# A change to a kernel

A Trainium2 kernel in raw Bass. Each change is traced through the code before it is run; then its result is given, and at the end why.

## The inputs

From the reference program:

~~~python
kernel_name = 'mk_recurrent_d1_jaxref_r4_699e76'
~~~

The reference program's inputs, by name, type and shape:

~~~text
L0_attn_x: float32 [4, 512, 512]
L0_attn_wq: float32 [2048, 512]
L0_attn_wk: float32 [512, 512]
L0_attn_wv: float32 [512, 512]
L0_attn_wo: float32 [512, 2048]
L0_ffn_gate_w: float32 [512, 1536]
L0_ffn_up_w: float32 [512, 1536]
L0_ffn_down_w: float32 [1536, 512]
L0_ffn_gate_scale: float32 [1536]
L0_ffn_up_scale: float32 [1536]
L0_ffn_down_scale: float32 [512]
~~~

## The kernel

This version passes the check below. Parts that the changes do not touch are left out, as marked.

~~~python
from contextlib import ExitStack
import concourse.bass as bass
from concourse import mybir
F32 = mybir.dt.float32
F32R = mybir.dt.float32r
I32 = mybir.dt.int32
ALU = mybir.AluOpType
ACT = mybir.ActivationFunctionType
P = 128
NB, S, D = 4, 512, 512
H, HKV, DH = 16, 4, 128
FF = 1536
EPS = 1e-5
KT = D // P
TT = S // P
MT = FF // P
NG = HKV
HG = H // HKV
PT = 1 + HG
ROT = DH // 2
HALF = S // 2
BLOCKS = [(2, 0, 2, 2, 2), (2, 2, 2, 2, 2), (3, 0, HG, 3, 1), (0, 0, HG, 1, 1), (1, 0, HG, 1, 1), (0, 0, HG, 0, 1)]
NBL = len(BLOCKS)
OTILES = [(slice(0, 2), slice(HALF, S)), (slice(2, 4), slice(HALF, S)),
          (slice(0, HG), slice(P, 2 * P)), (slice(0, HG), slice(0, P))]
ODONE = [2, 2, 4, 5]
OF_BLOCK = [0, 1, None, 2, 2, 3]
NOT = len(OTILES)
LAG = 3
VD = HALF // P
QD = HG // 2
SC = QD
NEL = SC + NBL
SRING = 5
HEAD = 3
RRING = 3
FLAG = 2
FRING = 3
PARTS = 3
XRING = 6
ORDER = [1, 2, 3, 0]
LGROUPS = [(0, 2), (2, 4), (4, 8), (8, 12), (12, 16)]
SLABS = 2
WRING = 3
WHOLE = PARTS * KT * P
GU = 2 * KT * P
PIECES = ([(m, c * KT * P, (c + 1) * KT * P) for c0, c1 in ((0, 2), (2, PARTS)) for m in range(SLABS) for c in range(c0, c1)]
          + [(m, 0, WHOLE) for m in range(SLABS, MT)])
NPIECES = len(PIECES)
UNITS = [(s, m) for m in range(MT) for s in (0, 1)] + [(s, m) for s in (2, 3) for m in range(MT)]
NU = len(UNITS)
UNIT = {sm: u for u, sm in enumerate(UNITS)}
TRING = 3
QK = 1 + HG
VT_AT = {(2, m): 2 * TT + m for m in range(TT)} | {(3, m): 3 * TT + m for m in range(TT)}
NV = NB * TT
VSLOT = 2
VFIRST = 4
SPILL = 4
LND = 4
DECAY_JOBS = [(2, 0), (2, 1), (0, 0), (0, 1), (1, 0), (1, 1), (3, 0), (3, 1)]
REFETCH = {2: 0, 3: 1, 4: 0, 5: 1}
VD_AT = {}
for x, t in enumerate((1, 3, 5, 7, 9, 11, 13, 15)):
    for half in range(2):
        VD_AT[2 + (t + half) // MT, (t + half) % MT] = (x, half)
AW_FROM = 6
EXP_MASK = 0x7F800000
F8_SCALE = 1.5 * 2.0**20
F8_FLOOR = 1.5 * 2.0**14
def attention_mlp_kernel(nc, x_nat, x_t, attn_w, wv_tab, out_w, mlp_w, scales, rope_tab, decay_tab, q_decay_tab,
                         k_decay_tab, ident_in, out):
    ctx = ExitStack()
    with ctx:
        sem = lambda name: ctx.enter_context(nc.semaphore(name))
        def sb(name, shape, dt=F32, scope=ctx):
            return scope.enter_context(nc.sbuf_tensor(name, shape, dt))
        v_dram = nc.dram_tensor("v_split", (NB, NG, P, 2, TT, DH), F32, kind="Internal").ap()
        vd_dram = nc.dram_tensor("v_decayed", (NB, NG, P, VD, 2, S), F32, kind="Internal").ap()
        xn_dram = nc.dram_tensor("xn_split", (NB, P, 2, KT, S), F32, kind="Internal").ap()
        g_dram = nc.dram_tensor("mlp_gate", (KT, P, NB * S), F32, kind="Internal").ap()
# ... lines 82 to 125 left out
        rot1 = sb("rot1", [P, RRING, S])
# ... lines 127 to 138 left out
        ow = sb("ow", [P, 2, HG, D], F32R)
        o_r = sb("o_r", [P, 2, HG, S], F32R)
        acc = sb("acc", [P, NB, KT, S])
        fin = stage_all[:].rearrange("p (u t) s -> p u t s", t=2)
        bank = [ctx.enter_context(nc.psum_tensor(f"bank{i}", [P, 512], F32)) for i in range(8)]
# ... lines 144 to 146 left out
        o_ps = [bank[3], bank[6], bank[7], bank[3]]
        inter_ps = o_ps[0:2]
        proj_ps = [bank[4], bank[5], bank[0], bank[1], bank[2]]
        out_ps = [bank[4], bank[6], bank[5], bank[4]]
        def st_bank(n):
            return bank[7] if is_first(n) else bank[3]
        tail_ps = [[bank[5], bank[0], bank[4], bank[1]], [bank[2], bank[6], bank[7], bank[5]]]
        TAIL = [(half, u) for half in (1, 0) for u in range(KT)]
        def tail_in(u):
            return tail_sb[:, :, u, :]
        def proj_bank(n, tile):
            return ([bank[4], bank[5], bank[6], bank[4], bank[5]] if is_first(n) else proj_ps)[tile]
        kt_ps = bank[7]
        def v_bank(v):
            return bank[4 + v] if v < TT else bank[v - TT] if v < 2 * TT else bank[7]
        def v_slot(v):
            return v_first[v % VFIRST // 2][:, v % 2] if v < 2 * TT else vs[:, v % VSLOT]
        def v_ring(v):
            return (v % VFIRST, v // VFIRST) if v < 2 * TT else (VFIRST + v % VSLOT, (v - 2 * TT) // VSLOT)
        def xn_of(s):
            return xn12[:, s - 1] if s in (1, 2) else xn0[:]
# ... lines 168 to 173 left out
        fin_ld = [sem(f"fin_ld{u}") for u in range(KT)]
        stored = [sem(f"stored{u}") for u in range(KT)]
        tail_ld = [sem(f"tail_ld{u}") for u in range(KT)]; tail_stored = sem("tail_stored")
# ... lines 177 to 195 left out
        fin_p = sem("fin_p"); fin_d = sem("fin_d")
        tail_out = sem("tail_out"); tail_acc = sem("tail_acc"); tail_p = sem("tail_p"); tail_d = sem("tail_d")
        block = ctx.enter_context(nc.Block())
        def ln_ps(i):
            return bank[i % TT] if i < 2 * TT else bank[7]
        def ready(m, down=False):
            if m < SLABS:
                return 2 * SLABS + m + 1 if down else 2 * m + 2
            return PARTS * SLABS + 2 * (m - SLABS) + (2 if down else 1)
        def slot(e):
            return (e + VD) % SRING
        def prior(n, e):
            return n * NEL + (e - SRING + 1 if e >= SRING else e + SRING - NEL + 1 if e < NEL - SRING else e - NEL + 1)
        def run_steps(eng, step):
            def group(g, final):
                step(g * NB, g, 0, start=True, final=final)
                with eng.Fori(1, NB - 1) as b:
                    step(b + g * NB, g, b, final=final)
                step(g * NB + (NB - 1), g, NB - 1, edge=not final, final=final, last=final)
            group(0, False)
            with eng.Fori(1, NG - 1) as g:
                group(g, False)
            group(NG - 1, True)
        @block.sync
        def _(sp):
            def load_x(i):
                if i >= XRING:
                    sp.wait_ge(ln_t, i - XRING + 1)
                sp.dma_start(stage[:, i % XRING, :], x_nat[ORDER[i // TT], :, i % TT, :]).then_inc(x_in[i % XRING], 16)
            def load_piece(q):
                m, c0, c1 = PIECES[q]
                sp.dma_start(wst[:, m, c0:c1], mlp_w[m, :, c0:c1]).then_inc(w_first[q], 16)
            def load_w(m):
                if m >= WRING:
                    sp.wait_ge(w_ready, ready(m - WRING, down=True))
                sp.dma_start(wst[:, m % WRING, :], mlp_w[m]).then_inc(w_in[m % WRING], 16)
            def spill_xn(s):
                sp.wait_ge(ln_lo, TT * (s + 1))
                sp.dma_start(xn_dram[ORDER[s]], xn_of(s).bitcast(F32)).then_inc(xn_out0 if s == 0 else xn_out, 16)
            def spill_last(i):
                a, k = i // 2, i % 2 * 2
                sp.wait_ge(ln_lo, NB * TT)
                sp.dma_start(xn_dram[ORDER[NB - 1], :, a, k:k + 2, :], xn0[:, a, k:k + 2, :].bitcast(F32)).then_inc(xn_out, 16)
            def store_gates(s):
                for d in range(KT):
                    sp.wait_ge(gate_d, s * KT + d + 1)
                    sp.dma_start(g_dram[d, :, bass.ts(ORDER[s], S)], gout[:, d, :]).then_inc(gate_out, 16)
            def load_decay(g):
                sp.dma_start(decay[:], decay_tab[g]).then_inc(decay_in, 16)
                sp.dma_start(q_decay[:], q_decay_tab[g]).then_inc(decay_in, 16)
            def load_aw(g):
                sp.dma_start(stage[:, 0:PT, :], attn_w[g]).then_inc(aw_in, 16)
            def store_v(v):
                s, j = divmod(v, TT)
                sp.wait_ge(v_lo, v + 1)
                for part in range(2):
                    sp.dma_start(v_dram[ORDER[s], :, :, part, j, :].rearrange("g p e -> p g e"),
                                 v_slot(v)[:, part]).then_inc(v_out[v_ring(v)[0]], 16)
            def fetch_v(x):
                s, j = DECAY_JOBS[x]
                r = REFETCH[x]
                if x == 2:
                    for i in range(VFIRST):
                        sp.wait_ge(v_out[i], 32 * (2 * TT // VFIRST))
                sp.wait_ge(v_out[VFIRST + r], 32 * (TT // VSLOT))
                if x >= 4:
                    sp.wait_ge(raw_d, x - 1)
                for part in range(2):
                    sp.dma_start(vs[:, r, part], v_dram[ORDER[s], :, :, part, j, :].rearrange("g p e -> p g e")).then_inc(v_back[r], 16)
            def store_vd(x, half):
                s, j = DECAY_JOBS[x]
                for g in (2 * half, 2 * half + 1):
                    y = NG * x + g
                    sp.wait_ge(vd_lo, y + 1)
                    sp.dma_start(vd_dram[ORDER[s], g, :, j], vd_split[:, y % 2].bitcast(F32)).then_inc(vd_out[y % 2], 16)
# ... lines 271 to 327 left out
            def load_v(b, g):
                sp.dma_start(v_r[:].bitcast(F32), v_dram[b, g]).then_inc(v_in, 16)
            def load_vd(b, g):
                sp.dma_start(vd_r[:].bitcast(F32), vd_dram[b, g]).then_inc(vd_in, 16)
# ... lines 332 to 335 left out
            def load_xn(n, b):
                sp.wait_ge(proj_d, n * PT + PT)
                sp.dma_start(xn0[:].bitcast(F32), xn_dram[b]).then_inc(xn_in, 16)
            def load_fin(b, u):
                if b >= 1:
                    sp.wait_ge(stored[u], 16 * b)
                sp.dma_start(fin[:, u, 0, :], x_t[u, :, bass.ts(b, S)]).then_inc(fin_ld[u], 16)
                sp.dma_start(fin[:, u, 1, :], g_dram[u, :, bass.ts(b, S)]).then_inc(fin_ld[u], 16)
            def store_fin(b, u):
                sp.wait_ge(fin_d, b * KT + u + 1)
                sp.dma_start(out[u, :, bass.ts(b, S)], fin[:, u, 0, :]).then_inc(stored[u], 16)
            def group(g, final):
                for b in range(NB):
# ... lines 349 to 369 left out
                        load_v((b + 1) % NB, g + (b + 1) // NB)
                    if final and b < NB - 1:
                        store_fin(b, 0)
                    if not (final and b >= NB - 2):
                        load_xn(n + 1, (b + 2) % NB)
                    if final and b < NB - 1:
                        if b == NB - 2:
                            load_tail(0)
                        for u in range(1, KT):
                            store_fin(b, u)
                            if b < NB - 2:
                                load_fin(b + 1, u - 1)
                            else:
                                load_tail(u)
                        if b < NB - 2:
                            load_fin(b + 1, KT - 1)
            def load_tail(u):
                tokens = slice((NB - 1) * S, NB * S)
                if u == 0:
                    sp.wait_ge(proj_d, NG * NB * PT)
                sp.dma_start(tail_in(u)[:, 0, :], x_t[u, :, tokens]).then_inc(tail_ld[u], 16)
                sp.dma_start(tail_in(u)[:, 1, :], g_dram[u, :, tokens]).then_inc(tail_ld[u], 16)
            def last_stores():
                for k, (half, u) in enumerate(TAIL):
                    sp.wait_ge(tail_d, k + 1)
                    sp.dma_start(out[u, :, bass.ts((NB - 1) * 2 + half, HALF)],
                                 tail_in(u)[:, 0, bass.ts(half, HALF)]).then_inc(tail_stored, 16)
            load_xn(0, 1)
            store_gates(3)
            with sp.Fori(0, NG - 1) as g:
                group(g, False)
            group(NG - 1, True)
            last_stores()
            for u in range(KT):
                sp.wait_ge(stored[u], 16 * (NB - 1))
            sp.wait_ge(tail_stored, 16 * len(TAIL))
        @block.scalar
        def _(act):
            def norm(i):
                act.wait_ge(rstd_d, i // TT + 2)
                act.activation(stage[:, i % XRING, :], stage[:, i % XRING, :], ACT.Identity,
                               bias=nmr[:, i:i + 1], scale=rstd[:, i:i + 1]).then_inc(normed, 1)
            def norm_hi(i):
                s, j = divmod(i, TT)
                act.wait_ge(ln_t, i + 1)
                if i == 3 * TT:
                    act.wait_ge(xn_out0, 16)
                act.copy(xn_of(s)[:, 0, :, bass.ts(j, P)],
                         ln_ps(i)[:].rearrange("p (k c) -> p k c", k=KT)).then_inc(ln_hi, 1)
            def w_floor(q):
                m, c0, c1 = PIECES[q]
                act.wait_ge(k_exp, q + 1)
                act.activation(mag[:, c0:c1], mag[:, c0:c1], ACT.Relu, bias=floor_b[:],
                               scale=F8_SCALE).then_inc(k_made, 1)
            def silu_gate(s, m):
                u = UNIT[s, m]
                act.wait_ge(gu_done, 2 * u + 1)
                if s == 0 and m >= 2:
                    act.wait_ge(f_lo, m - 1)
                elif s >= 2:
                    act.wait_ge(f_lo, (s - 1) * MT + m + 1)
                if s == 1 and m in (KT, KT + 2):
                    act.wait_ge(v_out[2 + (m - KT) // 2], 32 * (2 * TT // VFIRST))
                dst = fz0[:, m % 2, :] if s == 0 else f_all[:, m, :]
                act.activation(dst, gu_ps[(2 * u) % 3][:], ACT.Silu, scale=scale_sb[:, m:m + 1]).then_inc(silu_d, 1)
            def fuse_hi(e):
                s, m = divmod(e, MT)
                act.wait_ge(f_d, UNIT[s, m] + 1)
                if e >= FRING:
                    act.wait_ge(down_d, e - FRING + 1)
                src = fz0[:, m % 2, :] if s == 0 else f_all[:, m, :]
                act.copy(fsplit[:, e % FRING, 0, :], src).then_inc(f_hi, 1)
            def gates(s):
                act.wait_ge(down_d, s * MT + MT)
                if s >= 1:
                    act.wait_ge(gate_out, s * (16 * KT))
                for d in range(KT):
                    act.activation(gout[:, d, :], down_ps[d][:], ACT.Silu,
                                   scale=scale_sb[:, 2 * MT + d:2 * MT + d + 1]).then_inc(gate_d, 1)
            def aw_split_hi(g, t):
                act.wait_ge(aw_in, g * 16 + 16)
                act.copy(aw[:, 0, t, :, :], stage[:, t, :]).then_inc(aw_hi, 1)
            def wv_split_hi(k):
                act.wait_ge(wv_in[k], 16)
                act.copy(wv[:, 0, k, :], wv_raw[:, k, :]).then_inc(wv_hi, 1)
# ... lines 455 to 466 left out
            def vd_round(x, half):
                for g in (2 * half, 2 * half + 1):
                    y = NG * x + g
                    act.wait_ge(vd_m, y + 1)
                    if y >= 2:
                        act.wait_ge(vd_out[y % 2], 16 * (y // 2))
                    act.copy(vd_split[:, y % 2, 0, :], vd_sb[:, y % 2, :]).then_inc(vd_hi, 1)
# ... lines 474 to 539 left out
            def ow_split_hi(g, h):
                act.wait_ge(ow_in, g * 16 + 16)
                if h == 0:
                    act.wait_ge(out_d, g * (NB * KT) + KT)
                act.copy(ow[:, 0, h, :], stage[:, h, :]).then_inc(ow_hi, 1)
            def qk_round(n, r):
                first = is_first(n)
                act.wait_ge(qk_sum, n * QK + r + 1)
                if not first:
                    act.wait_ge(score_d, n * NBL)
                dst = k_r[:, 0, :] if r == 0 else q_r[:, 0, r - 1, :]
                act.copy(dst, rot1[:, r % RRING, :]).then_inc(qk_hi, 1)
            def turn(n, r):
                first = is_first(n)
                ps = proj_bank(n, r)
                act.wait_ge(proj_d, n * PT + r + 1)
                if r >= RRING:
                    act.wait_ge(qk_sum, n * QK + r - RRING + 1)
                elif r == 0 and not first:
                    act.wait_ge(qk_sum, n * QK)
                act.copy(rot2[0:ROT, r % RRING, :], ps[ROT:, :])
                act.copy(rot2[ROT:, r % RRING, :], ps[0:ROT, :]).then_inc(turned, 1)
            def kn_round(n):
                act.wait_ge(kt_d, n + 1)
                act.copy(kn_r[:, 0, :, :], kt_ps[:, 0:HALF].rearrange("p (t e) -> p t e", t=VD)).then_inc(kn_hi, 1)
            def st_round(n):
                act.wait_ge(state_d, n + 1)
                act.copy(st_r[:, 0, :, :], st_bank(n)[:].rearrange("p (h e) -> p h e", h=HG)).then_inc(st_hi, 1)
            def decayed_round(n, e):
                if e < SC:
                    act.wait_ge(q_decayed, n * HG + 2 * e + 2)
                else:
                    act.wait_ge(decayed, n * NBL + e - SC + 1)
                if e >= SRING:
                    act.wait_ge(d_used, prior(n, e))
                else:
                    if_later(n, lambda: act.wait_ge(d_used, prior(n, e)))
                act.copy(d_r[:, slot(e), 0, :], d_sb[:, slot(e), :]).then_inc(d_hi, 1)
            def projections(n, beside={}):
                for other in beside.get(0, ()):
                    other()
                for r in range(1, QK):
                    for other in beside.get(r, ()):
                        other()
                    turn(n, r)
                    qk_round(n, r - 1)
                    for other in beside.get(-r, ()):
                        other()
                    if r == 2:
                        kn_round(n)
                for other in beside.get(QK, ()):
                    other()
                decayed_round(n, 0)
                qk_round(n, QK - 1)
                decayed_round(n, 1)
                for other in beside.get("state", ()):
                    other()
                st_round(n)
            def o_round(n, i):
                act.wait_ge(d_used, n * NEL + SC + ODONE[i] + 1)
                if i == 0:
                    act.wait_ge(out_d, n * KT + KT)
                hs, qs = OTILES[i]
                act.copy(o_r[:, 0, hs, qs], o_ps[i][:].rearrange("p (h c) -> p h c", h=hs.stop - hs.start)).then_inc(o_hi, 1)
            def step(n, g, b, start=False, edge=False, final=False, last=False):
                for t in range(HEAD, NBL):
                    decayed_round(n, SC + t)
                    if edge and t == HEAD:
                        aw_split_hi(g + 1, 0)
                for i in range(2):
                    o_round(n, i)
                if edge:
                    aw_split_hi(g + 1, 1)
                elif not last:
                    turn(n + 1, 0)
                for i in range(2, NOT):
                    o_round(n, i)
                if edge:
                    aw_split_hi(g + 1, 2)
                    turn(n + 1, 0)
                if last:
                    return
                beside = {}
                if edge:
                    beside = {r: [lambda t=t: aw_split_hi(g + 1, t) for t in ts] for r, ts in ((0, (3, 4)),)}
                if start:
                    beside = {r: [lambda h=h: ow_split_hi(g, h) for h in hs] for r, hs in ((0, (0, 1, 2)), (1, (3,)))}
                projections(n + 1, beside)
                for t in range(HEAD):
                    decayed_round(n + 1, SC + t)
            first = (NB - 1) * MT
            gates(NB - 2)
            fuse_hi(first + 1)
            turn(0, 0)
            fuse_hi(first + 2)
            projections(0, {1: [lambda: fuse_hi(first + 3)], -1: [lambda: fuse_hi(first + 4)],
                            2: [lambda: fuse_hi(first + 5)],
                            3: [lambda: fuse_hi(first + 6), lambda: fuse_hi(first + 7)],
                            4: [lambda: fuse_hi(first + 8), lambda: fuse_hi(first + 9)],
                            QK: [lambda: fuse_hi(first + 10), lambda: fuse_hi(first + 11)],
                            "state": [lambda: gates(NB - 1)]})
            for t in range(HEAD):
                decayed_round(0, SC + t)
            run_steps(act, step)
        @block.vector
        def _(dve):
            def tile_stats(i):
                dve.wait_ge(x_in[i % XRING], 16 * (i // XRING + 1))
                dve.bn_stats(stats[:, i, :], stage[:, i % XRING, :]).then_inc(stats_d, 1)
            def mean_var(grp):
                i0, i1 = LGROUPS[grp]
                dve.wait_ge(stats_d, i1)
                for i in range(i0, i1):
                    dve.bn_aggr(mv[:, i, :], stats[:, i, :]).then_inc(aggr_d, 1)
                dve.wait_ge(aggr_d, i1)
                dve.tensor_scalar(rs[:, 0, i0:i1], mv[:, i0:i1, 1], EPS, None, ALU.add).then_inc(var_d, 1)
            def inv_std(grp):
                i0, i1 = LGROUPS[grp]
                c = 3 * grp
                guess = rs[:, 1, i0:i1]
                dve.wait_ge(pow_d, grp + 1)
                dve.tensor_tensor(rs[:, 2, i0:i1], guess, rs[:, 0, i0:i1], ALU.mult).then_inc(newton, 1)
                dve.wait_ge(newton, c + 1)
                dve.scalar_tensor_tensor(out=rs[:, 3, i0:i1], in0=rs[:, 2, i0:i1], scalar=-0.5, in1=guess,
                                         op0=ALU.mult, op1=ALU.mult).then_inc(newton, 1)
                dve.wait_ge(newton, c + 2)
                dve.scalar_tensor_tensor(out=rstd[:, i0:i1], in0=rs[:, 3, i0:i1], scalar=1.5, in1=guess,
                                         op0=ALU.add, op1=ALU.mult).then_inc(newton, 1)
                dve.wait_ge(newton, c + 3)
                dve.scalar_tensor_tensor(out=nmr[:, i0:i1], in0=mv[:, i0:i1, 0], scalar=-1.0, in1=rstd[:, i0:i1],
                                         op0=ALU.mult, op1=ALU.mult).then_inc(rstd_d, 1)
            def norm(i):
                dve.wait_ge(rstd_d, 1 if i < LGROUPS[0][1] else 2)
                dve.tensor_scalar(stage[:, i % XRING, :], stage[:, i % XRING, :], rstd[:, i:i + 1], nmr[:, i:i + 1],
                                  ALU.mult, ALU.add).then_inc(normed, 1)
            def norm_lo(i):
                s, j = divmod(i, TT)
                dve.wait_ge(ln_hi, i + 1)
                hi, lo = (xn_of(s)[:, part, :, bass.ts(j, P)] for part in range(2))
                dve.tensor_tensor(lo, ln_ps(i)[:].rearrange("p (k c) -> p k c", k=KT), hi.bitcast(F32),
                                  ALU.subtract).then_inc(ln_lo, 1)
# ... lines 681 to 706 left out
            def fuse(s, m):
                u = UNIT[s, m]
                f = fz0[:, m % 2, :] if s == 0 else f_all[:, m, :]
                dve.wait_ge(gu_done, 2 * u + 2)
                dve.wait_ge(silu_d, u + 1)
                dve.scalar_tensor_tensor(out=f, in0=gu_ps[(2 * u + 1) % 3][:], scalar=scale_sb[:, MT + m:MT + m + 1],
                                         in1=f, op0=ALU.mult, op1=ALU.mult).then_inc(f_d, 1)
            def wv_split_lo(k):
                dve.wait_ge(wv_hi, k + 1)
                dve.tensor_tensor(wv[:, 1, k, :], wv_raw[:, k, :], wv[:, 0, k, :].bitcast(F32), ALU.subtract).then_inc(wv_lo, 1)
            def v_rest(v):
                dve.wait_ge(v_hi, v + 1)
                dve.tensor_tensor(v_slot(v)[:, 1].bitcast(F32R), v_bank(v)[:].rearrange("p (g e) -> p g e", g=NG),
                                  v_slot(v)[:, 0], ALU.subtract).then_inc(v_lo, 1)
# ... lines 721 to 736 left out
            def vd_rest(x, half):
                for g in (2 * half, 2 * half + 1):
                    y = NG * x + g
                    dve.wait_ge(vd_hi, y + 1)
                    dve.tensor_tensor(vd_split[:, y % 2, 1, :], vd_sb[:, y % 2, :], vd_split[:, y % 2, 0, :].bitcast(F32),
                                      ALU.subtract).then_inc(vd_lo, 1)
            def aw_split_lo(g, t):
                dve.wait_ge(aw_hi, g * PT + t + 1)
                dve.tensor_tensor(aw[:, 1, t, :, :],
                                  stage[:, t, :].rearrange("p (k c) -> p k c", k=KT),
                                  aw[:, 0, t, :, :].bitcast(F32), ALU.subtract).then_inc(aw_lo, 1)
# ... lines 748 to 834 left out
            def ow_split_lo(g, h):
                dve.wait_ge(ow_hi, g * HG + h + 1)
                dve.tensor_tensor(ow[:, 1, h, :], stage[:, h, :], ow[:, 0, h, :].bitcast(F32),
                                  ALU.subtract).then_inc(ow_lo, 1)
            dve.wait_ge(rope_in, 16)
            def rotate(n, r):
                first = is_first(n)
                dve.wait_ge(turned, n * QK + r + 1)
                if r >= RRING:
                    dve.wait_ge(qk_lo, n * QK + r - RRING + 1)
                    if r == RRING:
                        dve.wait_ge(kt_d, n + 1)
                    else:
                        dve.wait_ge(q_decayed, n * HG + r - RRING)
                elif r == 0 and not first:
                    dve.wait_ge(qk_lo, n * QK)
                    dve.wait_ge(q_decayed, n * HG)
                dve.tensor_tensor(rot1[:, r % RRING, :], proj_bank(n, r)[:], rope[:, 0, :], ALU.mult)
                dve.tensor_tensor(rot2[:, r % RRING, :], rot2[:, r % RRING, :], rope[:, 1, :],
                                  ALU.mult).then_inc(rot_d, 1)
            def qk_rest(n, r):
                dve.wait_ge(qk_hi, n * QK + r + 1)
                dst, hi = (k_r[:, 1, :], k_r[:, 0, :]) if r == 0 else (q_r[:, 1, r - 1, :], q_r[:, 0, r - 1, :])
                dve.tensor_tensor(dst, rot1[:, r % RRING, :], hi.bitcast(F32), ALU.subtract).then_inc(qk_lo, 1)
            def q_decay_head(n, h):
                e = h // 2
                if h % 2 == 0:
                    if_later(n, lambda: dve.wait_ge(d_lo, prior(n, e)))
                dve.tensor_tensor(d_sb[:, slot(e), bass.ts(h % 2, HALF)], rot1[:, (h + 1) % RRING, HALF:S],
                                  q_decay[:, h, :], ALU.mult).then_inc(q_decayed, 1)
            def kn_rest(n):
                dve.wait_ge(kn_hi, n + 1)
                dve.tensor_tensor(kn_r[:, 1, :, :], kt_ps[:, 0:HALF].rearrange("p (t e) -> p t e", t=VD),
                                  kn_r[:, 0, :, :].bitcast(F32), ALU.subtract).then_inc(kn_lo, 1)
            def st_rest(n):
                dve.wait_ge(st_hi, n + 1)
                dve.tensor_tensor(st_r[:, 1, :, :], st_bank(n)[:].rearrange("p (h e) -> p h e", h=HG),
                                  st_r[:, 0, :, :].bitcast(F32), ALU.subtract).then_inc(st_lo, 1)
            def projections(n, g, tables=None, beside={}, after={}):
                for other in beside.get(0, ()):
                    other()
                for r in range(1, QK):
                    for other in beside.get(r, ()):
                        other()
                    rotate(n, r)
                    qk_rest(n, r - 1)
                    if r == 2:
                        kn_rest(n)
                    if r == 2 and tables is not None:
                        dve.wait_ge(decay_in, tables * 32 + 32)
                    if r >= 2:
                        q_decay_head(n, r - 2)
                    for other in after.get(r, ()):
                        other()
                qk_rest(n, QK - 1)
                q_decay_head(n, HG - 1)
            def decay_block(n, t):
                j, h0, nh, i0, ni = BLOCKS[t]
                e = SC + t
                dve.wait_ge(score_d, n * NBL + t + 1)
                if e >= SRING:
                    dve.wait_ge(d_lo, prior(n, e))
                else:
                    if_later(n, lambda: dve.wait_ge(d_lo, prior(n, e)))
                by_head = lambda ap: ap.rearrange("p (h i c) -> p h i c", h=nh, i=ni)
                dve.tensor_tensor(by_head(d_sb[:, slot(e), :]), by_head(sc_ps[t % TRING][:]),
                                  decay[:, h0:h0 + nh, i0 - j:i0 - j + ni, :], ALU.mult).then_inc(decayed, 1)
            def o_rest(n, i):
                dve.wait_ge(o_hi, n * NOT + i + 1)
                hs, qs = OTILES[i]
                dve.tensor_tensor(o_r[:, 1, hs, qs], o_ps[i][:].rearrange("p (h c) -> p h c", h=hs.stop - hs.start),
                                  o_r[:, 0, hs, qs].bitcast(F32), ALU.subtract).then_inc(o_lo, 1)
            def accumulate(n, g, b, u):
                dve.wait_ge(out_d, n * KT + KT + u + 1)
                if is_first(g):
                    dve.tensor_copy(acc[:, b, u, :], out_ps[u][:]).then_inc(acc_d, 1)
                    return
                dve.tensor_tensor(acc[:, b, u, :], out_ps[u][:], acc[:, b, u, :], ALU.add).then_inc(acc_d, 1)
            def finish(n, b, u):
                dve.wait_ge(acc_d, n * KT + KT + u + 1)
                dve.wait_ge(fin_ld[u], b * 32 + 32)
                dve.tensor_tensor(fin[:, u, 1, :], acc[:, b, u, :], fin[:, u, 1, :], ALU.mult).then_inc(fin_p, 1)
                dve.wait_ge(fin_p, b * KT + u + 1)
                dve.tensor_tensor(fin[:, u, 0, :], fin[:, u, 1, :], fin[:, u, 0, :], ALU.add).then_inc(fin_d, 1)
            def tail_piece(k):
                half, u = TAIL[k]
                b, cols = NB - 1, bass.ts(half, HALF)
                x, gate = tail_in(u)[:, 0, cols], tail_in(u)[:, 1, cols]
                dve.wait_ge(tail_out, k + 1)
                dve.tensor_tensor(acc[:, b, u, cols], tail_ps[k // KT][u][:, 0:HALF], acc[:, b, u, cols],
                                  ALU.add).then_inc(tail_acc, 1)
                dve.wait_ge(tail_ld[u], 32)
                dve.wait_ge(tail_acc, k + 1)
                dve.tensor_tensor(gate, acc[:, b, u, cols], gate, ALU.mult).then_inc(tail_p, 1)
                dve.wait_ge(tail_p, k + 1)
                dve.tensor_tensor(x, gate, x, ALU.add).then_inc(tail_d, 1)
            def step(n, g, b, start=False, edge=False, final=False, last=False):
                def collect(u):
                    accumulate(n, g, b, u)
                    if final and u < KT - 1:
                        finish(n, b, u)
                for t in range(HEAD, NBL):
                    decay_block(n, t)
                    if edge and t == HEAD:
                        aw_split_lo(g + 1, 0)
                for i in range(2):
                    o_rest(n, i)
                if edge:
                    aw_split_lo(g + 1, 1)
                elif not last:
                    rotate(n + 1, 0)
                for i in range(2, NOT):
                    o_rest(n, i)
                if final and not start:
                    finish(n - 1, b - 1, KT - 1)
                if edge:
                    aw_split_lo(g + 1, 2)
                    rotate(n + 1, 0)
                if not last:
                    beside = {}
                    if edge:
                        beside = {r: [lambda t=t: aw_split_lo(g + 1, t) for t in ts] for r, ts in ((0, (3, 4)),)}
                    if start:
                        beside = {r: [lambda h=h: ow_split_lo(g, h) for h in hs] for r, hs in ((0, (0, 1, 2)), (1, (3,)))}
                    after = {r: [lambda u=r - 2: collect(u)] for r in (2, 3, 4)}
                    projections(n + 1, g + 1 if edge else g, g + 1 if edge else None, beside, after)
                if last:
                    for k in range(len(TAIL)):
                        tail_piece(k)
                    return
                st_rest(n + 1)
                for t in range(HEAD):
                    decay_block(n + 1, t)
                collect(KT - 1)
            rotate(0, 0)
            projections(0, 0, 0)
            st_rest(0)
            for t in range(HEAD):
# ... lines 973 to 977 left out
        def _(pool):
            pool.memset(floor_b[:], -F8_FLOOR).then_inc(floor_c, 1)
            pool.memset(minus_half[:], -0.5).then_inc(pow_c, 1)
            pool.wait_ge(pow_c, 1)
            def power(grp):
                i0, i1 = LGROUPS[grp]
                pool.wait_ge(var_d, grp + 1)
                pool.tensor_tensor(rs[:, 1, i0:i1], rs[:, 0, i0:i1], minus_half[:, 0:i1 - i0], ALU.pow).then_inc(pow_d, 1)
            def fuse_rest(e):
                s, m = divmod(e, MT)
                src = fz0[:, m % 2, :] if s == 0 else f_all[:, m, :]
                pool.wait_ge(f_hi, e + 1)
                pool.tensor_tensor(fsplit[:, e % FRING, 1, :], src, fsplit[:, e % FRING, 0, :].bitcast(F32),
                                   ALU.subtract).then_inc(f_lo, 1)
# ... lines 992 to 1004 left out
            def decayed_rest(n, e):
                pool.wait_ge(d_hi, n * NEL + e + 1)
                pool.tensor_tensor(d_r[:, slot(e), 1, :], d_sb[:, slot(e), :],
                                   d_r[:, slot(e), 0, :].bitcast(F32), ALU.subtract).then_inc(d_lo, 1)
            def projections(n, beside={}):
                for r in range(QK):
                    for other in beside.get(r, ()):
                        other()
                    pool.wait_ge(rot_d, n * QK + r + 1)
                    pool.tensor_tensor(rot1[:, r % RRING, :], rot1[:, r % RRING, :], rot2[:, r % RRING, :],
                                       ALU.add).then_inc(qk_sum, 1)
                for other in beside.get(QK, ()):
                    other()
                for e in range(SC):
                    decayed_rest(n, e)
            def step(n, g, b, start=False, edge=False, final=False, last=False):
                for t in range(HEAD, NBL):
                    decayed_rest(n, SC + t)
                if last:
                    return
                projections(n + 1)
                for t in range(HEAD):
                    decayed_rest(n + 1, SC + t)
            first = (NB - 1) * MT
            fuse_rest(first + 1)
            projections(0, {1: [lambda: fuse_rest(first + 2), lambda: fuse_rest(first + 3)],
# ... lines 1031 to 1038 left out
        def _(pe):
            def products(dst, pairs, start=True, stop=True):
                for x, (a, b) in enumerate(pairs):
                    last = pe.matmul(dst, a, b, start=start and x == 0, stop=stop and x == len(pairs) - 1)
                return last
            SPLIT = [(0, 0), (0, 1), (1, 0)]
            def v_part(v, parts):
                s, j = divmod(v, TT)
                for x in parts:
                    a, c = SPLIT[x]
                    last = products(v_bank(v)[:], [(xn_of(s)[:, a, k, bass.ts(j, P)], wv[:, c, k, :]) for k in range(KT)],
                                    start=x == 0, stop=x == len(SPLIT) - 1)
                return last
            def v_first_high(v):
                pe.wait_ge(ln_hi, v + 1)
                if v == 0:
                    pe.wait_ge(wv_hi, KT)
                v_part(v, (0,))
            def v_first_rest(v):
                if v == 0:
                    pe.wait_ge(wv_lo, KT)
                pe.wait_ge(ln_lo, v + 1)
                v_part(v, (1, 2)).then_inc(v_d, 1)
            def v_tile(v):
                if v < 2 * TT:
                    pe.wait_ge(ln_lo, v + 1)
                elif v in (2 * TT, 3 * TT):
                    pe.wait_ge(ln_lo, v + TT)
                else:
                    pe.wait_ge(v_lo, v)
                v_part(v, range(len(SPLIT))).then_inc(v_d, 1)
            def ln_transpose(i):
                pe.wait_ge(normed, i + 1)
# ... lines 1072 to 1080 left out
            def free_bank(q):
                if q >= 3:
                    pe.wait_ge(f_d if (q - 3) % 2 else silu_d, (q - 3) // 2 + 1)
                else:
                    pe.wait_ge(v_lo, q + 1)
            def gate_up_half(u, side, part):
                s, m = UNITS[u]
                return products(gu_ps[(2 * u + side) % 3][:], [(gu_w[:, m, side, k, :], xn_of(s)[:, part, k, :]) for k in range(KT)],
                                start=(part == 0), stop=(part == 1))
# ... lines 1090 to 1168 left out
            def transpose_k(n):
                pe.wait_ge(qk_sum, n * QK + 1)
                if not is_first(n):
                    pe.wait_ge(o_lo, (n - 1) * NOT + 3)
                else:
                    pe.wait_ge(v_lo, NV)
                for j in range(VD):
                    last = pe.transpose(kt_ps[:, bass.ts(j, P)], rot1[:, 0, bass.ts(j, P)], ident[:])
                last.then_inc(kt_d, 1)
            def state(n):
                pe.wait_ge(kn_lo, n + 1)
                if_later(n, lambda: pe.wait_ge(o_lo, n * NOT))
                pe.wait_ge(vd_in, n * 16 + 16)
                for j in range(VD):
                    last = products(st_bank(n)[:], [(kn_r[:, a, j, :], vd_r[:, j, c, :]) for a, c in SPLIT],
                                    start=(j == 0), stop=(j == VD - 1))
                last.then_inc(state_d, 1)
            def inter(n):
                pe.wait_ge(st_lo, n + 1)
                if is_first(n):
                    pe.wait_ge(gate_d, NB * KT)
                else:
                    pe.wait_ge(acc_d, n * KT + 2)
                for x in range(QD):
                    pe.wait_ge(d_lo, n * NEL + x + 1)
                    tile = inter_ps[x][:].rearrange("p (h c) -> p h c", h=2)
                    for h in range(2):
                        last = products(tile[:, h, :], [(st_r[:, a, 2 * x + h, :], d_r[:, slot(x), c, bass.ts(h, HALF)])
                                                        for a, c in SPLIT], start=(h == 0), stop=False)
                    last.then_inc(d_used, 1)
            def projections(n, g_edge=None, skip_first=1, beside={}):
                for tile in range(skip_first, PT):
                    project(n, tile, g_edge)
                    if tile == 2:
                        transpose_k(n)
                    for other in beside.get(tile, ()):
                        other()
            def scores(n, t):
                j, h0, nh, i0, ni = BLOCKS[t]
                if t >= TRING:
                    pe.wait_ge(decayed, n * NBL + t - TRING + 1)
                else:
                    pe.wait_ge(qk_lo, n * QK + 1 + h0 + nh)
                    if is_first(n):
                        pe.wait_ge(gate_d, (NB - 1) * KT + t + 1)
                products(sc_ps[t % TRING][:], [(k_r[:, a, bass.ts(j, P)], q_r[:, c, h0:h0 + nh, i0 * P:(i0 + ni) * P])
                                               for a, c in SPLIT]).then_inc(score_d, 1)
            def times_v(n, t):
                j, h0, nh, i0, ni = BLOCKS[t]
# ... lines 1218 to 1221 left out
                if t == NBL - 1:
                    pe.wait_ge(o_lo, n * NOT + 1)
                pe.wait_ge(d_lo, n * NEL + e + 1)
                if OF_BLOCK[t] is None:
# ... lines 1226 to 1228 left out
                    last.then_inc(d_used, 1)
                else:
                    x = OF_BLOCK[t]
                    products(o_ps[x][:], pairs(slice(0, S)), start=t in (3, 5), stop=t in ODONE).then_inc(d_used, 1)
            def last_out_projection(n):
                pe.wait_ge(acc_d, n * KT + KT)
                for k, (half, u) in enumerate(TAIL):
                    if u == 0:
                        pe.wait_ge(o_lo, n * NOT + (NOT if half == 0 else 2))
                    if k == len(TAIL) - 1:
                        pe.wait_ge(tail_acc, 1)
                    products(tail_ps[k // KT][u][:, 0:HALF], [(ow[:, a, h, bass.ts(u, P)], o_r[:, c, h, bass.ts(half, HALF)])
                                                              for h in range(HG) for a, c in SPLIT]).then_inc(tail_out, 1)
            def out_projection(n, g, u):
                if u == 0:
                    pe.wait_ge(rot_d, n * QK + QK + 1)
                elif u == 2:
                    pe.wait_ge(rot_d, n * QK + QK + 2)
                elif u == KT - 1:
                    pe.wait_ge(acc_d, n * KT + KT + 1)
                products(out_ps[u][:], [(ow[:, a, h, bass.ts(u, P)], o_r[:, c, h, :])
                                        for h in range(HG) for a, c in SPLIT]).then_inc(out_d, 1)
            def step(n, g, b, start=False, edge=False, final=False, last=False):
                g_edge = g + 1 if edge else None
                for t in range(HEAD, NBL + LAG):
                    if t < NBL:
                        scores(n, t)
                    if t == NBL and not last:
                        project(n + 1, 0, g_edge)
                    if t >= LAG:
                        times_v(n, t - LAG)
                if last:
                    last_out_projection(n)
                    return
                def first_out():
                    pe.wait_ge(o_lo, n * NOT + NOT)
                    if start:
                        pe.wait_ge(ow_lo, g * HG + HG)
                    out_projection(n, g, 0)
                projections(n + 1, g_edge, beside={2: [first_out], 3: [lambda: out_projection(n, g, 1)],
                                                   4: [lambda: out_projection(n, g, 2)]})
                state(n + 1)
                out_projection(n, g, KT - 1)
                for t in range(HEAD):
                    scores(n + 1, t)
                inter(n + 1)
            first = (NB - 1) * MT
            project(0, 0, 0)
            down(first)
            project(0, 1, 0)
# ... lines 1279 to 1295 left out
def is_first(n):
    return isinstance(n, int) and n == 0
def if_later(n, wait):
    if not is_first(n):
        wait()
# ... lines 1301 to 1316 left out
    return rope, c(decay), c(q_decay), c(k_decay), np.eye(P, dtype=f)
def kernel(L0_attn_x, L0_attn_wq, L0_attn_wk, L0_attn_wv, L0_attn_wo, L0_ffn_gate_w, L0_ffn_up_w, L0_ffn_down_w,
# ... lines 1319 to 1340 left out
    args = [nc.dram_tensor(f"in_{k}", a.shape, F32, kind="ExternalInput").ap() for k, a in arrays.items()]
    out = nc.dram_tensor("out_t", (KT, P, NB * S), F32, kind="ExternalOutput").ap()
# ... lines 1343 to 1347 left out
~~~

## The check

Each version is built for the chip and then run in the instruction-level simulator with its race detector on. The run must end, and the outputs must be finite and agree with the reference within bounds. A version can fail by a data race, a semaphore race, a deadlock, NaN or inf, wrong values, a read of memory that it has not written, or a refusal by the build. The simulator fills memory that was never written with NaN and refuses most reads of bytes that still belong to an earlier tile.

## Change 1, to the kernel above

~~~diff
--- before.py
+++ after.py
@@ -150,8 +150,8 @@
         out_ps = [bank[4], bank[6], bank[5], bank[4]]
         def st_bank(n):
             return bank[7] if is_first(n) else bank[3]
-        tail_ps = [[bank[5], bank[0], bank[4], bank[1]], [bank[2], bank[6], bank[7], bank[5]]]
-        TAIL = [(half, u) for half in (1, 0) for u in range(KT)]
+        tail_ps = [bank[5], bank[0], bank[4], bank[1], bank[2], bank[6]]
+        TAIL = [(0, slice(HALF, S)), (1, slice(HALF, S)), (2, slice(0, S)), (3, slice(0, S)), (0, slice(0, HALF)), (1, slice(0, HALF))]
         def tail_in(u):
             return tail_sb[:, :, u, :]
         def proj_bank(n, tile):
@@ -373,16 +373,16 @@
                     if not (final and b >= NB - 2):
                         load_xn(n + 1, (b + 2) % NB)
                     if final and b < NB - 1:
-                        if b == NB - 2:
-                            load_tail(0)
-                        for u in range(1, KT):
-                            store_fin(b, u)
-                            if b < NB - 2:
+                        store_fin(b, 1)
+                        if b < NB - 2:
+                            load_fin(b + 1, 0)
+                            for u in range(2, KT):
+                                store_fin(b, u)
                                 load_fin(b + 1, u - 1)
-                            else:
+                            load_fin(b + 1, KT - 1)
+                        else:
+                            for u in range(KT):
                                 load_tail(u)
-                        if b < NB - 2:
-                            load_fin(b + 1, KT - 1)
             def load_tail(u):
                 tokens = slice((NB - 1) * S, NB * S)
                 if u == 0:
@@ -390,10 +390,12 @@
                 sp.dma_start(tail_in(u)[:, 0, :], x_t[u, :, tokens]).then_inc(tail_ld[u], 16)
                 sp.dma_start(tail_in(u)[:, 1, :], g_dram[u, :, tokens]).then_inc(tail_ld[u], 16)
             def last_stores():
-                for k, (half, u) in enumerate(TAIL):
+                for k, (u, cols) in enumerate(TAIL):
+                    if k in (2, 3):
+                        store_fin(NB - 2, k)
                     sp.wait_ge(tail_d, k + 1)
-                    sp.dma_start(out[u, :, bass.ts((NB - 1) * 2 + half, HALF)],
-                                 tail_in(u)[:, 0, bass.ts(half, HALF)]).then_inc(tail_stored, 16)
+                    sp.dma_start(out[u, :, (NB - 1) * S + cols.start:(NB - 1) * S + cols.stop],
+                                 tail_in(u)[:, 0, cols]).then_inc(tail_stored, 16)
             load_xn(0, 1)
             store_gates(3)
             with sp.Fori(0, NG - 1) as g:
@@ -595,6 +597,7 @@
                 for other in beside.get("state", ()):
                     other()
                 st_round(n)
+                decayed_round(n, SC)
             def o_round(n, i):
                 act.wait_ge(d_used, n * NEL + SC + ODONE[i] + 1)
                 if i == 0:
@@ -625,7 +628,7 @@
                 if start:
                     beside = {r: [lambda h=h: ow_split_hi(g, h) for h in hs] for r, hs in ((0, (0, 1, 2)), (1, (3,)))}
                 projections(n + 1, beside)
-                for t in range(HEAD):
+                for t in range(1, HEAD):
                     decayed_round(n + 1, SC + t)
             first = (NB - 1) * MT
             gates(NB - 2)
@@ -638,7 +641,7 @@
                             4: [lambda: fuse_hi(first + 8), lambda: fuse_hi(first + 9)],
                             QK: [lambda: fuse_hi(first + 10), lambda: fuse_hi(first + 11)],
                             "state": [lambda: gates(NB - 1)]})
-            for t in range(HEAD):
+            for t in range(1, HEAD):
                 decayed_round(0, SC + t)
             run_steps(act, step)
         @block.vector
@@ -886,8 +889,8 @@
                         q_decay_head(n, r - 2)
                     for other in after.get(r, ()):
                         other()
+                q_decay_head(n, HG - 1)
                 qk_rest(n, QK - 1)
-                q_decay_head(n, HG - 1)
             def decay_block(n, t):
                 j, h0, nh, i0, ni = BLOCKS[t]
                 e = SC + t
@@ -917,11 +920,11 @@
                 dve.wait_ge(fin_p, b * KT + u + 1)
                 dve.tensor_tensor(fin[:, u, 0, :], fin[:, u, 1, :], fin[:, u, 0, :], ALU.add).then_inc(fin_d, 1)
             def tail_piece(k):
-                half, u = TAIL[k]
-                b, cols = NB - 1, bass.ts(half, HALF)
+                u, cols = TAIL[k]
+                b, width = NB - 1, cols.stop - cols.start
                 x, gate = tail_in(u)[:, 0, cols], tail_in(u)[:, 1, cols]
                 dve.wait_ge(tail_out, k + 1)
-                dve.tensor_tensor(acc[:, b, u, cols], tail_ps[k // KT][u][:, 0:HALF], acc[:, b, u, cols],
+                dve.tensor_tensor(acc[:, b, u, cols], tail_ps[k][:, 0:width], acc[:, b, u, cols],
                                   ALU.add).then_inc(tail_acc, 1)
                 dve.wait_ge(tail_ld[u], 32)
                 dve.wait_ge(tail_acc, k + 1)
@@ -931,7 +934,7 @@
             def step(n, g, b, start=False, edge=False, final=False, last=False):
                 def collect(u):
                     accumulate(n, g, b, u)
-                    if final and u < KT - 1:
+                    if final and u < KT - 2:
                         finish(n, b, u)
                 for t in range(HEAD, NBL):
                     decay_block(n, t)
@@ -945,25 +948,27 @@
                     rotate(n + 1, 0)
                 for i in range(2, NOT):
                     o_rest(n, i)
-                if final and not start:
-                    finish(n - 1, b - 1, KT - 1)
-                if edge:
-                    aw_split_lo(g + 1, 2)
-                    rotate(n + 1, 0)
-                if not last:
-                    beside = {}
-                    if edge:
-                        beside = {r: [lambda t=t: aw_split_lo(g + 1, t) for t in ts] for r, ts in ((0, (3, 4)),)}
-                    if start:
-                        beside = {r: [lambda h=h: ow_split_lo(g, h) for h in hs] for r, hs in ((0, (0, 1, 2)), (1, (3,)))}
-                    after = {r: [lambda u=r - 2: collect(u)] for r in (2, 3, 4)}
-                    projections(n + 1, g + 1 if edge else g, g + 1 if edge else None, beside, after)
                 if last:
                     for k in range(len(TAIL)):
                         tail_piece(k)
                     return
+                if final and not start:
+                    for u in (KT - 2, KT - 1):
+                        finish(n - 1, b - 1, u)
+                if edge:
+                    aw_split_lo(g + 1, 2)
+                    rotate(n + 1, 0)
+                beside = {}
+                if edge:
+                    beside = {r: [lambda t=t: aw_split_lo(g + 1, t) for t in ts] for r, ts in ((0, (3, 4)),)}
+                if start:
+                    beside = {r: [lambda h=h: ow_split_lo(g, h) for h in hs] for r, hs in ((0, (0, 1, 2)), (1, (3,)))}
+                after = {r: [lambda u=r - 2: collect(u)] for r in (2, 3)}
+                projections(n + 1, g + 1 if edge else g, g + 1 if edge else None, beside, after)
                 st_rest(n + 1)
-                for t in range(HEAD):
+                decay_block(n + 1, 0)
+                collect(KT - 2)
+                for t in range(1, HEAD):
                     decay_block(n + 1, t)
                 collect(KT - 1)
             rotate(0, 0)
@@ -1017,10 +1022,18 @@
                     other()
                 for e in range(SC):
                     decayed_rest(n, e)
+            def finish(n, b, u):
+                pool.wait_ge(acc_d, n * KT + KT + u + 1)
+                pool.wait_ge(fin_ld[u], b * 32 + 32)
+                pool.tensor_tensor(fin[:, u, 1, :], acc[:, b, u, :], fin[:, u, 1, :], ALU.mult).then_inc(fin_p, 1)
+                pool.wait_ge(fin_p, b * KT + u + 1)
+                pool.tensor_tensor(fin[:, u, 0, :], fin[:, u, 1, :], fin[:, u, 0, :], ALU.add).then_inc(fin_d, 1)
             def step(n, g, b, start=False, edge=False, final=False, last=False):
                 for t in range(HEAD, NBL):
                     decayed_rest(n, SC + t)
                 if last:
+                    for u in (KT - 2, KT - 1):
+                        finish(n - 1, b - 1, u)
                     return
                 projections(n + 1)
                 for t in range(HEAD):
@@ -1232,13 +1245,13 @@
                     products(o_ps[x][:], pairs(slice(0, S)), start=t in (3, 5), stop=t in ODONE).then_inc(d_used, 1)
             def last_out_projection(n):
                 pe.wait_ge(acc_d, n * KT + KT)
-                for k, (half, u) in enumerate(TAIL):
-                    if u == 0:
-                        pe.wait_ge(o_lo, n * NOT + (NOT if half == 0 else 2))
-                    if k == len(TAIL) - 1:
-                        pe.wait_ge(tail_acc, 1)
-                    products(tail_ps[k // KT][u][:, 0:HALF], [(ow[:, a, h, bass.ts(u, P)], o_r[:, c, h, bass.ts(half, HALF)])
-                                                              for h in range(HG) for a, c in SPLIT]).then_inc(tail_out, 1)
+                for k, (u, cols) in enumerate(TAIL):
+                    if k == 0:
+                        pe.wait_ge(o_lo, n * NOT + 2)
+                    elif k == 2:
+                        pe.wait_ge(o_lo, n * NOT + NOT)
+                    products(tail_ps[k][:, 0:cols.stop - cols.start], [(ow[:, a, h, bass.ts(u, P)], o_r[:, c, h, cols])
+                                                                       for h in range(HG) for a, c in SPLIT]).then_inc(tail_out, 1)
             def out_projection(n, g, u):
                 if u == 0:
                     pe.wait_ge(rot_d, n * QK + QK + 1)
@@ -1266,10 +1279,10 @@
                         pe.wait_ge(ow_lo, g * HG + HG)
                     out_projection(n, g, 0)
                 projections(n + 1, g_edge, beside={2: [first_out], 3: [lambda: out_projection(n, g, 1)],
-                                                   4: [lambda: out_projection(n, g, 2)]})
+                                                   4: [lambda: scores(n + 1, 0), lambda: out_projection(n, g, 2)]})
                 state(n + 1)
                 out_projection(n, g, KT - 1)
-                for t in range(HEAD):
+                for t in range(1, HEAD):
                     scores(n + 1, t)
                 inter(n + 1)
             first = (NB - 1) * MT
~~~

### Trace

1. Hunks in order.
- `tail_ps`/`TAIL`: eight half-width pieces become six, over banks 5, 0, 4, 1, 2, 6; two of them are 512 columns wide.
- SP `group`: at `b == NB - 2`, `store_fin(b, 1)` and then four `load_tail`; the stores of u = 2, 3 leave this place. At earlier b the stores and `load_fin` keep their pairing.
- `last_stores`: takes over `store_fin(NB - 2, 2)` and `store_fin(NB - 2, 3)`; touches `fin_d`, `stored`, `tail_d`, `tail_stored`.
- ACT: `decayed_round(n, SC)` moves into `projections`; both later loops start at 1.
- DVE `projections`: `q_decay_head(n, HG - 1)` now precedes `qk_rest(n, QK - 1)`; touches `rot1`, `d_sb`, `q_decayed`, `qk_lo`.
- DVE `tail_piece`, `collect`, `step`: new widths; finishes of u = 2, 3 deferred to the next step; `collect(2)` moves behind `decay_block(n + 1, 0)`.
- Pool: a `finish` for u = 2, 3 of the step before the last; increments `fin_p` and `fin_d`.
- PE: `last_out_projection` over the new `TAIL`; `scores(n + 1, 0)` moves beside tile 4.

2. Tail pieces. k = 0, 1 write 256 columns of banks 5 and 0, k = 2, 3 write 512 of banks 4 and 1, and k = 4, 5 write 256 of banks 2 and 6. 512 fp32 is one 2 KiB bank, which the Trainium skill gives as the limit of one matmul output. Coverage: u = 0 and 1 get both halves, u = 2 and 3 the whole width. Does bank 6 still hold unread data of `o_ps[1]`? `pe.wait_ge(o_lo, n * NOT + NOT)` at k = 2 precedes k = 5, so every `o_rest` has read. Banks 4 and 5 as `out_ps` are covered by `pe.wait_ge(acc_d, n * KT + KT)`. The definition of `sc_ps` is left out, so banks 0, 1, 2 are judged only by this: the last score blocks are read by `decay_block`, and `times_v` waits on `d_lo` behind it. No fault is seen here.

3. `o_lo` thresholds. The upper half of `o_r` is made by OTILES 0 and 1, so `n * NOT + 2` serves k = 0, 1; the full-width pieces and the lower halves come after the wait for all four. Closed.

4. SP order. In the final group at b = 0: stores 0, 1, load 0, store 2, load 1, store 3, loads 2 and 3. Store 2 waits `fin_d` 3, which DVE reaches in step b = 1 through `for u in (KT - 2, KT - 1)`. The older order already held SP at store 3 until that same place in the step. At b = 2, SP waits `fin_d` 9 and 10, then issues the tail loads. At k = 2 and 3 of `last_stores` it waits 11 and 12. The end wait `stored[u]` of 48 counts three stores for each u. Lines 349 to 369 are left out in the middle; no cycle shows in the printed part.

5. Two engines on `fin_p` and `fin_d`. Could Pool's increment meet a wait meant for DVE's? DVE makes 1 to 10: (0,0) to (1,3), then (2,0), (2,1). Pool first waits `acc_d` for u = 2 of step 14. On DVE that accumulate stands behind `finish(n, 2, 1)` in a strict FIFO queue, so Pool's 11 and 12 come later. The multiply's `fin_p` is waited on before DVE's add as well. Pool's operands `acc` and `fin` are SBUF, legal for it, and its loads are covered by `fin_ld[u]` at 96. This closes.

6. ACT and PE moves. `decayed_round(n, SC)` waits `decayed` at `n * NBL + 1`; DVE gives it after `st_rest(n)`, which needs only `st_hi`, given just before in `st_round(n)`. No cycle. `scores(n + 1, 0)` has h0 = 0, nh = 2, so it waits `qk_lo` at `(n + 1) * QK + 3`, which DVE reaches in trip r = 3 without tile 4's result. The projection of tile 4 has already been issued. No cycle here either; `project` is left out.

7. The DVE swap. `q_decay_head(n, h)` reads `rot1[:, (h + 1) % RRING, HALF:S]`. For h = 3 that is slot 4 % 3 = 1. Its only wait is `if h % 2 == 0: if_later(... d_lo ...)`, so h = 3 has none. Who writes slot 1 for r = 4? DVE `rotate(n, 4)` writes the product with `rope[:, 0, :]`; then Pool waits `rot_d` at `n * QK + 5` and adds `rot2[:, 1, :]` in place, incrementing `qk_sum` to `n * QK + 5`. The head needs that sum.

8. Which wait orders the read behind Pool's add? First trip, n = 0:
- r = 2: `rotate(0, 2)`, `qk_rest(0, 1)` waits `qk_hi` 2, then head 0 reads slot 1. ACT's `qk_round(0, 1)` waited `qk_sum` 2, so Pool's add for r = 1 is done.
- r = 3: `qk_rest(0, 2)` waits `qk_hi` 3; head 1 reads slot 2, covered by `qk_sum` 3.
- r = 4: `rotate(0, 4)` waits `turned` 5, `qk_lo` 2 and `q_decayed` 1, and writes slot 1. `qk_rest(0, 3)` waits `qk_hi` 4, so `qk_sum` 4; head 2 reads slot 0, covered.
- After the loop the older order was `qk_rest(0, 4)`, with `qk_hi` 5 and hence `qk_sum` 5, then head 3 on slot 1. Now head 3 comes first, with DVE having observed only `qk_hi` 4.

9. Could another wait supply it? For n = 0, `after` and `beside` are empty, and nothing stands between head 2 and head 3. Later steps run `after` only at r = 2 and 3, and those wait on `out_d`, `acc_d` and `fin_ld`; they stand before `rotate(n, 4)` or have no link to r = 4's sum. `qk_hi` 4 comes from ACT's round of r = 3, which precedes the r = 4 sum. So Pool's read-modify-write of `rot1[:, 1, :]` and DVE's read of columns 256 to 511 are unordered. DVE and Pool are independent engines; the Trainium skill's overview calls unsynchronised access to one memory a real hazard.

10. Other effects of the swap. `qk_rest(n, 4)` still waits `qk_hi` 5. ACT's `qk_round(n, 4)` precedes `decayed_round(n, 1)`, so neither order starves. No deadlock preempts the race: head 3 can issue as soon as head 2 has.

11. Weighing. Steps 2 to 6 leave no printed fault, though some lines are hidden. Steps 7 to 9 give a missing order in the very first projection and in every later one. Depending on timing the head could also take the unsummed product and yield wrong values, but the race detector should meet the unordered pair first, at n = 0. The forecast is a data race between Pool's `rot1` add and DVE's `q_decay_head(n, HG - 1)`.

Verdict before the run: it fails with a data race (chance of passing: 4 in 100).

### Result

The version failed with a data race.

~~~text
RaceCondition: Single-core race (core 0)
READ(rot1) without proper synchronization with prior op WRITE(rot1) which is DVE instruction #295, but this READ is only synchronized with DVE instructions through #292.
Prior Instruction I-2784 : DVE TensorTensor wait:S[q_decayed]>=1 out=[dt.float32@rot1_set+512:[[1536, 128], [1, 512]]] in=[dt.float32@bank5_set:[[512, 128], [1, 512]], dt.float32@rope_set:[[1024, 128], [1, 512]]] op=AluOpType.mult 
Current Instruction I-2789 : DVE TensorTensor out=[dt.float32@d_sb_set+1792:[[2560, 128], [1, 256]]] in=[dt.float32@rot1_set+768:[[1536, 128], [1, 256]], dt.float32@q_decay_set+768:[[1024, 128], [1, 256]]] op=AluOpType.mult  update:S[q_decayed]++1
~~~

## Trying a fix

Steps 7 to 9 found this: I-2789 is head 3 reading `rot1` slot 1. The message pairs it with I-2784, `rotate(0, 4)`'s write, DVE #295 against #292. A wait on `qk_sum` orders both that write and Pool's add first, keeping the swap.

~~~diff
--- before.py
+++ after.py
@@ -890,4 +890,5 @@
                     for other in after.get(r, ()):
                         other()
+                dve.wait_ge(qk_sum, n * QK + QK)
                 q_decay_head(n, HG - 1)
                 qk_rest(n, QK - 1)
~~~

`qk_sum` at `n * QK + 5` follows Pool's wait on `rot_d`, so head 3 sees both the product and the sum. No cycle is added: `qk_rest(n, 4)` already needed that sum through ACT. The next `qk_sum` increment needs `rotate(n + 1, 0)`, behind this wait on DVE. The remaining risk is a hidden second fault: the earlier tail loads, `fin_d` incremented by two engines, or the moved scores. Chance of passing: 85 in 100.

The patched version passed the check.

The pass confirms that a wait on `qk_sum` was the only order missing for the simulator; the patched version was not run on a chip. The patch cures the fault and keeps head 3 ahead of `qk_rest(n, QK - 1)`. It gives up only an issue of head 3 before Pool's sum, which was never valid. Putting the two lines back in their old order would also do, at the price of the swap.

## Why change 1 failed

The message's rule decides: where no explicit drain stands between, a read needs a semaphore chain from the last write of its bytes, also where DVE made that write. Before the change, `qk_rest(n, QK - 1)` stood first and carried that chain through ACT's round.

The Trainium skill's page "VectorE: DVE Perf Modes" gives stale same-engine reads between two consecutive ops with no semaphore, and one intervening op removed them; three stand between here. So on a chip the Pool pair is the one to fear: the head can take the product without its `rot2` term.

The trace in hindsight. The forecast was right, and steps 7 to 9 decided it. The trace set Pool's read-modify-write against DVE's read; the message names DVE's own product write instead, a pair that the same missing wait leaves open.

Step 9's "which precedes the r = 4 sum" is not an order that the code gives: ACT's `qk_round(n, 3)` waits for no sum past the fourth and stands behind `turn(n, 4)`, so it may end before or after Pool's fifth sum. The step's conclusion stands, since `qk_hi` 4 does not depend on that sum.

Step 6's "needs only `st_hi`, given just before" holds for `st_rest`, but the step leaves out that `decay_block`, which gives `decayed`, also waits `score_d`, and for a later n `d_lo`.

Steps 2, 4 and 6 leaned on left-out lines. The patched version keeps the tail pieces, the Pool finishes and the moved score block, so its pass settles those doubts for the simulator.

To carry over. When a DVE read is moved ahead of a neighbour that carried the only wait, check which semaphore count still covers the last write of those bytes, both by another engine's in-place update and by DVE itself, since queue order alone does not cover a read after a write.
